# A change to a kernel

A Trainium2 kernel in raw Bass. Each change is traced through the code before it is run; then its result is given, and at the end why.

## The inputs

From the reference program:

~~~python
kernel_name = 'mk_conv_seq_d1_conv_nchw512_04e874'
_drawn_inputs = setup_inputs
def setup_inputs(seed: int = 0):
    np.random.seed(seed)
    _w = jnp.asarray
    def _rec_inputs():
        import jax
        import jax.numpy as jnp
        _gk = jax.random.key(seed)
        x = 7.22e-05 + 1 * jax.random.normal(jax.random.fold_in(_gk, 1), (16, 512, 32, 32), jnp.float32)
        return x
    x = _rec_inputs()
    def _L0_conv_setup():
        import jax, jax.numpy as jnp
        import numpy as np
        NUM_GROUPS = 32
        EPS = 1e-06
        def group_norm(x, gamma, beta):
            B, C, H, W = x.shape
            xg = x.reshape(B, NUM_GROUPS, C // NUM_GROUPS, H, W)
            mean = xg.mean(axis=(2, 3, 4), keepdims=True)
            var = xg.var(axis=(2, 3, 4), keepdims=True)
            xn = ((xg - mean) * jax.lax.rsqrt(var + EPS)).reshape(B, C, H, W)
            return xn * gamma[None, :, None, None] + beta[None, :, None, None]
        def conv1x1(x, w, b):
            return jnp.einsum('bchw,oc->bohw', x, w) + b[None, :, None, None]
        key = jax.random.key(seed)
        B, C, H, W = (16, 512, 32, 32)
        ks = jax.random.split(key, 12)
        s = 1.0 / np.sqrt(C)
        return {'x': jax.random.normal(ks[0], (B, C, H, W), dtype=jnp.float32), 'gn_gamma': jnp.ones((C,), dtype=jnp.float32), 'gn_beta': jnp.zeros((C,), dtype=jnp.float32), 'wq': jax.random.normal(ks[1], (C, C), dtype=jnp.float32) * s, 'bq': jnp.zeros((C,), dtype=jnp.float32), 'wk': jax.random.normal(ks[2], (C, C), dtype=jnp.float32) * s, 'bk': jnp.zeros((C,), dtype=jnp.float32), 'wv': jax.random.normal(ks[3], (C, C), dtype=jnp.float32) * s, 'bv': jnp.zeros((C,), dtype=jnp.float32), 'wp': jax.random.normal(ks[4], (C, C), dtype=jnp.float32) * s, 'bp': jnp.zeros((C,), dtype=jnp.float32)}
    _L0_conv_all = _L0_conv_setup()
    _L0_conv_in = {k: v for k, v in _L0_conv_all.items() if k in ('gn_gamma', 'gn_beta', 'wq', 'bq', 'wk', 'bk', 'wv', 'bv', 'wp', 'bp', )}
    del _L0_conv_all
    return {
        "x": x,
        "L0_conv_gn_gamma": _L0_conv_in["gn_gamma"],
        "L0_conv_gn_beta": _L0_conv_in["gn_beta"],
        "L0_conv_wq": _L0_conv_in["wq"],
        "L0_conv_bq": _L0_conv_in["bq"],
        "L0_conv_wk": _L0_conv_in["wk"],
        "L0_conv_bk": _L0_conv_in["bk"],
        "L0_conv_wv": _L0_conv_in["wv"],
        "L0_conv_bv": _L0_conv_in["bv"],
        "L0_conv_wp": _L0_conv_in["wp"],
        "L0_conv_bp": _L0_conv_in["bp"],
    }
def setup_inputs(seed=0):
    import zlib
    import numpy as np
    out = dict(_drawn_inputs(seed))
    spreads = {'L0_conv_gn_gamma': (1.0, 0.551),
     'L0_conv_gn_beta': (0.0, 0.1),
     'L0_conv_bq': (0.0, 0.8),
     'L0_conv_bk': (0.0, 0.8),
     'L0_conv_bv': (0.0, 0.1),
     'L0_conv_bp': (0.0, 0.1)}
    factors = {}
    for name, (base, spread) in spreads.items():
        noise = np.random.default_rng([zlib.crc32(name.encode()), seed]).standard_normal(out[name].shape)
        drawn = base * np.exp(spread * noise) if base else spread * noise
        out[name] = jnp.asarray(drawn.astype(out[name].dtype))
    for name, factor in factors.items():
        out[name] = (out[name] * factor).astype(out[name].dtype)
    return out
~~~

## The kernel

This version passes the check below. Parts that the changes do not touch are left out, as marked.

~~~python
from contextlib import ExitStack
import numpy as np
import concourse.bass as bass
from concourse import mybir
F32 = mybir.dt.float32
F32R = mybir.dt.float32r
ALU = mybir.AluOpType
# ... lines 8 to 14 stand in the diff
    NT = N // P
    HN = N // 2
    TH = NT // 2
    GROUP = C // 32
    EPS = 1e-6
    SCALE = float(C) ** -0.5
# ... lines 21 to 46 stand in the diff
    with ctx:
        def sb(name, shape, dt=F32):
            return ctx.enter_context(nc.sbuf_tensor(name, shape, dt))
        def sem(name):
            return ctx.enter_context(nc.semaphore(name))
        x_in = sb("x_in", [P, 2, N])
        xn_hi = [sb(f"xn_hi{p}", [P, KC, N], F32R) for p in range(2)]
# ... lines 54 to 70 stand in the diff
        u_bias = sb("u_bias", [P, KC])
        k_row = sb("k_row", [P, KC])
        o_bias = sb("o_bias", [P, KC])
# ... lines 74 to 77 left out
        t_bias = sb("t_bias", [P, 2, NT])
# ... lines 79 to 92 left out
        neg_shift = sb("neg_shift", [P, 2])
        row_sum = sb("row_sum", [P, 2])
        row_inv = sb("row_inv", [P, 2])
        with ExitStack() as early:
            w_q, w_k, w_v, w_pt = [early.enter_context(nc.sbuf_tensor(n, [P, KC, C], F32))
                                   for n in ("w_q", "w_k", "w_v", "w_pt")]
            x_0 = early.enter_context(nc.sbuf_tensor("x_0", [P, KC, N], F32))
            bias_dot = early.enter_context(nc.sbuf_tensor("bias_dot", [P, 3, C], F32))
        v_hi = sb("v_hi", [P, NT, C], F32R)
        v_lo = sb("v_lo", [P, NT, C], F32R)
# ... lines 103 to 122 stand in the diff
        s_uhi = sem("s_uhi")
        s_vhi = sem("s_vhi")
        s_exp = sem("s_exp")
        s_pthi = sem("s_pthi")
        s_free = sem("s_free")
        s_bias = sem("s_bias")
        s_bn = sem("s_bn")
        s_mv = sem("s_mv")
        s_mom1_hi = sem("s_mom1_hi")
        s_mom1 = sem("s_mom1")
# ... lines 133 to 136 left out
        s_mom2 = sem("s_mom2")
# ... lines 138 to 145 left out
        s_colout = sem("s_colout")
        s_max = sem("s_max")
# ... lines 148 to 153 stand in the diff
            return ap[bass.ds(b, 1), chunk * P:(chunk + 1) * P, n0:n0 + n].rearrange("a p i -> p (a i)")
        @block.sync
        def _(sp):
            def load_pair(b, pair):
                for j in range(2):
# ... lines 159 to 198 stand in the diff
            def step(instruction):
                instruction.then_inc(s_const, 1)
                done[0] += 1
# ... lines 202 to 213 stand in the diff
            pool.wait_ge(s_const, made)
            made = step(nc.gpsimd.affine_select(out=blocks, in_=blocks, compare_op=ALU.is_ge, fill=0.0, base=GROUP - 1,
                                                pattern=[[GROUP, P // GROUP], [0, GROUP]], channel_multiplier=-1))
# ... lines 217 to 219 left out
            for m in range(1 - NQ, NQ):
                made = step(nc.gpsimd.affine_select(out=diagonals, in_=diagonals, compare_op=ALU.not_equal, fill=1.0,
                                                    base=Q * m, pattern=[[-1, P]], channel_multiplier=1))
# ... lines 223 to 239 left out
        def _(pe):
            def product(acc, left_hi, left_lo, right_hi, right_lo, n, inc):
                for k in range(n):
                    nc.tensor.matmul(acc, left_hi(k), right_hi(k), start=(k == 0), stop=False)
                    nc.tensor.matmul(acc, left_hi(k), right_lo(k), start=False, stop=False)
# ... lines 245 to 282 stand in the diff
                            pix = slice(jh * HN, (jh + 1) * HN)
# ... lines 284 to 344 stand in the diff
                last.then_inc(s_acc, 1)
            pe.wait_ge(s_const, CONST_STEPS)
            pe.wait_ge(s_wq, 16)
            pe.wait_ge(s_wk, 16)
# ... lines 349 to 364 stand in the diff
                if j == 2:
# ... lines 366 to 372 stand in the diff
            body(B - 2, 0, True, False)
            body(B - 1, 1, False, False)
        @block.scalar
        def _(act):
            def split_x(b, p, chunk, src):
                act.wait_ge(s_y, KC * b + chunk + 1)
                nc.scalar.activation(xn_hi[p][:, chunk, :], src, ACT.Identity,
# ... lines 380 to 424 stand in the diff
            for g in range(KC):
                if g < 2:
# ... lines 427 to 430 left out
            for g in range(KC):
                split_u(g, *early_turn("U", g))
            for j in range(NT):
# ... lines 434 to 439 stand in the diff
            body(B - 2, 0, True, False)
            body(B - 1, 1, False, False)
        @block.vector
        def _(dve):
            def moments(src, k):
                for n in range(2):
                    last = nc.vector.bn_stats(bn[:, k, n * BN_OUT:(n + 1) * BN_OUT], src[:, n * HN:(n + 1) * HN])
                last.then_inc(s_bn, 1)
            def pair_moments(b, pair, j):
                dve.wait_ge(s_x[j], 16 * (set_of(b, pair)))
                moments(x_in[:, j, :], j)
            def aggregate(n):
                for k in range(n):
                    last = nc.vector.bn_aggr(mv[:, k, :], bn[:, k, :])
                last.then_inc(s_mv, 1)
            def split_moment(src, s, n, s_hi, s_lo):
                nc.vector.tensor_copy(mom[:, 0:n], src).then_inc(s_hi, 1)
                dve.wait_ge(s_hi, s + 1)
                nc.vector.tensor_tensor(mom[:, n:2 * n], src, mom[:, 0:n].bitcast(F32), ALU.subtract).then_inc(s_lo, 1)
            def split_mean(s, n):
                dve.wait_ge(s_mv, s + 1)
# ... lines 461 to 467 stand in the diff
                dve.wait_ge(s_free, at + 1)
                nc.vector.tensor_tensor(dev[:, 0:n], mv[:, 0:n, 0], mean[:, 0:n], ALU.subtract).then_inc(s_dev, 1)
                dve.wait_ge(s_dev, s + 1)
                nc.vector.tensor_tensor(sq[:, 0:n], dev[:, 0:n], dev[:, 0:n], ALU.mult).then_inc(s_sq, 1)
                dve.wait_ge(s_sq, s + 1)
                nc.vector.tensor_tensor(ex[:, 0:n], sq[:, 0:n], mv[:, 0:n, 1], ALU.add).then_inc(s_ex, 1)
                dve.wait_ge(s_ex, s + 1)
                split_moment(ex[:, 0:n], s, n, s_mom2_hi, s_mom2)
            def centre(s, n, k0, src):
                dve.wait_ge(s_rstd, s + 1)
                nc.vector.tensor_tensor(gain[:, 0:n], rstd[:, 0:n], vec[:, GAMMA, k0:k0 + n], ALU.mult).then_inc(s_gain, 1)
# ... lines 479 to 488 left out
            def add_kdot(b, chunk, src):
# ... lines 490 to 492 left out
                else:
                    dve.wait_ge(s_kdot, KC * b + chunk)
                    nc.vector.scalar_tensor_tensor(out=kdot[:], in0=src,
                                                   scalar=k_row[:, chunk:chunk + 1], in1=kdot[:], op0=ALU.mult,
                                                   op1=ALU.add).then_inc(s_kdot, 1)
            def partial_sums(n, src, width):
# ... lines 499 to 501 left out
                nc.vector.tensor_copy(col_hi[:, 0:width], kdot_q[:, 0:width]).then_inc(s_colhi, 1)
                dve.wait_ge(s_colhi, n + 1)
                nc.vector.tensor_tensor(col_lo[:, 0:width], kdot_q[:, 0:width], col_hi[:, 0:width].bitcast(F32),
                                        ALU.subtract).then_inc(s_collo, 1)
            def image_sums(b):
                dve.wait_ge(s_kdot, KC * b + KC)
                partial_sums(b + 2, kdot[:], N // Q)
            def read_columns(n, dst, width):
# ... lines 510 to 526 stand in the diff
                nc.vector.tensor_reduce(row_max[:, t % 2:t % 2 + 1], ps_e[:, t % 2, :], AX.X, ALU.max).then_inc(s_max, 1)
                dve.wait_ge(s_max, NT * b + t + 1)
                nc.vector.scalar_tensor_tensor(out=neg_shift[:, t % 2:t % 2 + 1], in0=row_max[:, t % 2:t % 2 + 1],
                                               scalar=t_bias[:, p, t:t + 1], in1=t_bias[:, p, t:t + 1], op0=ALU.add,
                                               op1=ALU.subtract, reverse1=True).then_inc(s_shift, 1)
            def normalise(b, t):
# ... lines 533 to 576 stand in the diff
                    centre(s, 2, 2 * pair, x_in)
                    split_x(bs, ps, 2 * pair, x_in[:, 0, :])
                for g in range(KC):
                    result(b, h, g, *at("O", h, g))
                    if stats and g == 0:
                        add_kdot(bs, 2 * pair, x_in[:, 0, :])
                        split_x(bs, ps, 2 * pair + 1, x_in[:, 1, :])
                    if stats and g == 1:
# ... lines 585 to 600 stand in the diff
                for k in range(KC):
                    if k == 0:
                        nc.vector.tensor_scalar(bias_dot[:, which, :], weight[:, 0, :], vec[:, column, 0:1], None,
                                                ALU.mult).then_inc(s_bdot, 1)
                    else:
                        dve.wait_ge(s_bdot, KC * which + k)
                        nc.vector.scalar_tensor_tensor(out=bias_dot[:, which, :], in0=weight[:, k, :],
                                                       scalar=vec[:, column, k:k + 1], in1=bias_dot[:, which, :],
                                                       op0=ALU.mult, op1=ALU.add).then_inc(s_bdot, 1)
# ... lines 610 to 637 left out
            dve.wait_ge(s_colout, 1)
            nc.vector.tensor_scalar(k_row[:], columns[:, 1, :], SCALE, None, ALU.mult).then_inc(s_bias, 1)
            nc.vector.tensor_scalar(u_bias[:], columns[:, 0, :], SCALE, None, ALU.mult).then_inc(s_bias, 1)
            nc.vector.tensor_tensor(k_tmp[:, 0, :], vec[:, BQ, :], vec[:, BK, :], ALU.mult).then_inc(s_bias, 1)
            dve.wait_ge(s_bias, 1)
            nc.vector.tensor_tensor(k_tmp[:, 1, :], k_row[:], vec[:, BETA, :], ALU.mult).then_inc(s_bias, 1)
            dve.wait_ge(s_bias, 4)
            nc.vector.tensor_reduce(k_sum[:], k_tmp[:], AX.X, ALU.add).then_inc(s_bias, 1)
            dve.wait_ge(s_bias, 5)
            nc.vector.scalar_tensor_tensor(out=k_const[:], in0=k_sum[:, 0:1], scalar=SCALE, in1=k_sum[:, 1:2],
                                           op0=ALU.mult, op1=ALU.add).then_inc(s_bias, 1)
            split_weight(m_hi, m_lo, 2, 1.0, KC + 2, *early_turn("M", 2))
# ... lines 650 to 661 stand in the diff
            aggregate(2)
            split_mean(1, 2)
            read_columns(1, columns[:, 0, :], KC)
            dve.wait_ge(s_colout, 2)
# ... lines 666 to 672 stand in the diff
                    spread(1, 2, *early_turn("S1", 1))
                if j == 4:
                    image_sums(0)
                if j == 5:
                    gathered(var, 2, *early_turn("S2", 1))
            centre(1, 2, 0, x_in)
            read_columns(2, t_bias[:, 0, :], NT)
# ... lines 680 to 685 stand in the diff
            body(B - 2, 0, True, False)
            body(B - 1, 1, False, False)
def kernel(**inputs):
# ... lines 689 to 694 left out
    arrays = {
# ... lines 696 to 700 left out
        "vecs": np.ascontiguousarray(np.stack(columns, axis=1)),
    }
# ... lines 703 to 708 stand in the diff
~~~

## The check

Each version is built for the chip and then run in the instruction-level simulator with its race detector on. The run must end, and the outputs must be finite and agree with the reference within bounds. A version can fail by a data race, a semaphore race, a deadlock, NaN or inf, wrong values, a read of memory that it has not written, or a refusal by the build. The simulator fills memory that was never written with NaN and refuses most reads of bytes that still belong to an earlier tile.

## Change 1, to the kernel above

~~~diff
--- before.py
+++ after.py
@@ -8,7 +8,7 @@
 ACT = mybir.ActivationFunctionType
 AX = mybir.AxisListType
 GAMMA, BETA, BQ, BK, BV, BP = range(6)
-def build(nc, x, wq, wk, wv, wpt, vecs, out):
+def build(nc, x, wq, wk, wv, wpt, vecs, scratch, out):
     B, C, N = x.shape
     P = 128
     KC = C // P
@@ -21,26 +21,27 @@
     BN_OUT = 6
     Q = 32
     NQ = P // Q
-    CONST_STEPS = 17
+    CONST_STEPS = 15
+    BANKS = 4
     def image_turns(has_next, has_next2):
-        return ([("S1", 0), ("S2", 0)] * has_next + [("U", 1, g) for g in range(KC)] + [("O", 0, g) for g in range(KC)]
-                + [("S1", 1), ("S2", 1)] * has_next2
-                + [("U", 0, g) for g in range(KC)] * has_next + [("O", 1, g) for g in range(KC)]
-                + [("V", j) for j in range(NT)] * has_next)
+        return ([("U", 1, 0), ("U", 1, 1)] + [("S1", 0)] * has_next + [("U", 1, 2), ("U", 1, 3)] + [("S2", 0)] * has_next
+                + [("O", 0, g) for g in range(KC)]
+                + [("U", 0, 0), ("U", 0, 1)] * has_next + [("S1", 1)] * has_next2 + [("U", 0, 2), ("U", 0, 3)] * has_next
+                + [("S2", 1)] * has_next2 + [("O", 1, g) for g in range(KC)] + [("V", j) for j in range(NT)] * has_next)
     TURNS = len(image_turns(True, True))
     FIRST = {what: n for n, what in enumerate(
         [("G", 0), ("G", 1), ("G", 2), ("S1", 0), ("G", 3), ("S2", 0)] + [("M", g) for g in range(KC)]
         + [("U", g) for g in range(KC)] + [("V", 0), ("V", 1), ("V", 2), ("S1", 1), ("V", 3), ("V", 4), ("V", 5),
                                            ("S2", 1), ("V", 6), ("V", 7)])}
-    assert TURNS % 2 == 0 and len(FIRST) % 2 == 0
+    assert TURNS % BANKS == 0 and len(FIRST) % BANKS == 0
     def turns(b, has_next=True, has_next2=True):
         start = len(FIRST) + TURNS * b
         if isinstance(b, int) and b == B - 1:
             start += len(image_turns(True, False)) - TURNS
         table = {what: n for n, what in enumerate(image_turns(has_next, has_next2))}
-        return lambda *what: (start + table[what], table[what] % 2)
+        return lambda *what: (start + table[what], table[what] % BANKS)
     def early_turn(*what):
-        return FIRST[what], FIRST[what] % 2
+        return FIRST[what], FIRST[what] % BANKS
     def set_of(b, pair):
         return 2 * b + pair - 1
     ctx = ExitStack()
@@ -54,17 +55,18 @@
         xn_lo = [sb(f"xn_lo{p}", [P, KC, N], F32R) for p in range(2)]
         u_hi = sb("u_hi", [P, KC, HN], F32R)
         u_lo = sb("u_lo", [P, KC, HN], F32R)
-        prob = sb("prob", [P, 2, N])
+        prob = sb("prob", [P, N])
+        blocks_out = sb("blocks_out", [P, NQ, NT, Q])
+        blocks_in = sb("blocks_in", [P, NQ, NT, Q])
         g_hi = sb("g_hi", [P, KC, C], F32R)
         g_lo = sb("g_lo", [P, KC, C], F32R)
         m_hi = sb("m_hi", [P, KC, C], F32R)
         m_lo = sb("m_lo", [P, KC, C], F32R)
-        res = sb("res", [P, KC, HN])
+        res = sb("res", [P, 2, HN])
         kdot = sb("kdot", [P, N])
         kdot_q = sb("kdot_q", [P, N // Q])
         col_hi = sb("col_hi", [P, N // Q], F32R)
         col_lo = sb("col_lo", [P, N // Q], F32R)
-        ident = sb("ident", [P, P])
         avg = sb("avg", [P, P], F32R)
         same = sb("same", [P, P], F32R)
         vec = sb("vec", [P, 6, KC])
@@ -103,20 +105,20 @@
         pt_hi = sb("pt_hi", [P, NT, HN], F32R)
         pt_lo = sb("pt_lo", [P, NT, HN], F32R)
         ps_e = ctx.enter_context(nc.psum_tensor("ps_e", [P, 2, N], F32))
-        ps_t = ctx.enter_context(nc.psum_tensor("ps_t", [P, N], F32))
-        ps_a = ctx.enter_context(nc.psum_tensor("ps_a", [P, 2, HN], F32))
+        ps_a = ctx.enter_context(nc.psum_tensor("ps_a", [P, BANKS, HN], F32))
         s_vec = sem("s_vec")
         s_wq, s_wk, s_wv, s_wpt = sem("s_wq"), sem("s_wk"), sem("s_wv"), sem("s_wpt")
         s_x0 = [sem(f"s_x0{k}") for k in range(KC)]
         s_x = [sem(f"s_x{j}") for j in range(2)]
-        s_res = [sem(f"s_res{g}") for g in range(KC)]
-        s_out = [sem(f"s_out{g}") for g in range(KC)]
+        s_res = [sem(f"s_res{g}") for g in range(2)]
+        s_out = [sem(f"s_out{g}") for g in range(2)]
+        s_spill = sem("s_spill")
+        s_fetch = sem("s_fetch")
         s_const = sem("s_const")
         s_var_eps = sem("s_var_eps")
         s_rstd = sem("s_rstd")
         s_acc = sem("s_acc")
         s_e = sem("s_e")
-        s_t = sem("s_t")
         s_col = sem("s_col")
         s_whi = sem("s_whi")
         s_xhi = sem("s_xhi")
@@ -148,6 +150,7 @@
         s_shift = sem("s_shift")
         s_inv = sem("s_inv")
         s_p = sem("s_p")
+        s_blocks = sem("s_blocks")
         s_ptlo = sem("s_ptlo")
         block = ctx.enter_context(nc.Block())
         def image_rows(ap, b, chunk, n0, n):
@@ -159,40 +162,69 @@
                     if not (isinstance(b, int) and b == 1 and pair == 0):
                         sp.wait_ge(s_kdot, KC * b + 2 * pair + j - 1)
                     sp.dma_start(x_in[:, j, :], image_rows(x, b, 2 * pair + j, 0, N)).then_inc(s_x[j], 16)
-            def load_residual(b, h):
+            def load_residual(b, h, g):
+                n = 2 * b + h
+                if not (isinstance(b, int) and b == 0 and h == 0 and g < 2):
+                    sp.wait_ge(s_out[g % 2], 16 * (2 * n + g // 2))
+                sp.dma_start(res[:, g % 2, :], image_rows(x, b, g, h * HN, HN)).then_inc(s_res[g % 2], 16)
+            def store(b, h, g, at):
+                sp.wait_ge(s_free, at("O", h, g)[0] + 1)
+                sp.dma_start(image_rows(out, b, g, h * HN, HN), res[:, g % 2, :]).then_inc(s_out[g % 2], 16)
+            def spill(b, t):
+                tiles, spilled = NT * b + t, 16 * NQ * (NT * b + t + 1)
+                if not isinstance(b, int):
+                    tiles, spilled = nc.sync.snap(tiles), nc.sync.snap(spilled)
+                sp.wait_ge(s_blocks, NT * b + t + 1)
+                for q in range(NQ):
+                    sp.dma_start(scratch[t, :, :, q, :].rearrange("r b e -> b r e"),
+                                 blocks_out[q * Q:(q + 1) * Q, :, :, :].rearrange("b r t a -> b r (t a)")
+                                 ).then_inc(s_spill, 16)
+                return t, tiles, spilled
+            def fetch(t, tiles, spilled):
+                sp.wait_ge(s_spill, spilled)
+                if not (isinstance(tiles, int) and tiles == 0):
+                    sp.wait_ge(s_ptlo, tiles)
+                sp.dma_start(blocks_in[:].rearrange("p q t a -> p (q t a)"),
+                             scratch[t].rearrange("r b q e -> (r b) (q e)")).then_inc(s_fetch, 16)
+            def half(b, h, at, tiles, load):
+                for n, (bt, t) in enumerate(tiles):
+                    counts = spill(bt, t)
+                    if n < 3:
+                        fetch(*counts)
                 for g in range(KC):
-                    if not (isinstance(b, int) and b == 0 and h == 0):
-                        sp.wait_ge(s_out[g], 16 * (2 * b + h))
-                    sp.dma_start(res[:, g, :], image_rows(x, b, g, h * HN, HN)).then_inc(s_res[g], 16)
-            def store(b, h, at):
-                for g in range(KC):
-                    sp.wait_ge(s_free, at("O", h, g)[0] + 1)
-                    sp.dma_start(image_rows(out, b, g, h * HN, HN), res[:, g, :]).then_inc(s_out[g], 16)
+                    store(b, h, g, at)
+                    if g < 2:
+                        load_residual(b, h, g + 2)
+                if len(tiles) == 4:
+                    fetch(*counts)
+                if load:
+                    load_pair(*load)
             def body(b, has_next, has_next2):
                 at = turns(b, has_next, has_next2)
-                store(b, 0, at)
-                if has_next2:
-                    load_pair(b + 2, 0)
-                load_residual(b, 1)
-                store(b, 1, at)
-                if has_next2:
-                    load_pair(b + 2, 1)
+                half(b, 0, at, [(b, 2), (b, 3), (b, 4), (b, 5)], (b + 2, 0) if has_next2 else None)
+                for g in range(2):
+                    load_residual(b, 1, g)
+                half(b, 1, at, [(b, 6), (b, 7)] + [(b + 1, 0), (b + 1, 1)] * has_next, (b + 2, 1) if has_next2 else None)
                 if has_next:
-                    load_residual(b + 1, 0)
+                    for g in range(2):
+                        load_residual(b + 1, 0, g)
             sp.dma_start(vec[:], vecs).then_inc(s_vec, 16)
             sp.dma_start(w_q[:], wq.rearrange("(k p) c -> p k c", p=P)).then_inc(s_wq, 16)
             for k in range(KC):
                 sp.dma_start(x_0[:, k, :], image_rows(x, 0, k, 0, N)).then_inc(s_x0[k], 16)
             load_pair(1, 0)
-            load_residual(0, 0)
+            for g in range(2):
+                load_residual(0, 0, g)
             load_pair(1, 1)
+            for t in range(2):
+                fetch(*spill(0, t))
             with nc.sync.Fori(0, B // 2 - 1) as i:
                 for p in range(2):
                     body(2 * i + p, True, True)
             body(B - 2, True, False)
             body(B - 1, False, False)
-            for g in range(KC):
-                sp.wait_ge(s_out[g], 16 * 2 * B)
+            for g in range(2):
+                sp.wait_ge(s_out[g], 16 * 4 * B)
         @block.gpsimd
         def _(pool):
             done = [0]
@@ -202,12 +234,9 @@
                 return done[0]
             step(nc.gpsimd.memset(eps[:], EPS))
             step(nc.gpsimd.memset(half_neg[:], -0.5))
-            step(nc.gpsimd.memset(ident[:], 0.0))
             step(nc.gpsimd.memset(kdot[:, 0:P], 1.0 / GROUP))
             made = step(nc.gpsimd.memset(kdot[:, P:2 * P], 0.0))
             pool.wait_ge(s_const, made)
-            step(nc.gpsimd.affine_select(out=ident[:], in_=ident[:], compare_op=ALU.not_equal, fill=1.0, base=0,
-                                         pattern=[[-1, P]], channel_multiplier=1))
             blocks = kdot[:, 0:P].rearrange("p (g c) -> p g c", c=GROUP)
             made = step(nc.gpsimd.affine_select(out=blocks, in_=blocks, compare_op=ALU.is_ge, fill=0.0, base=0,
                                                 pattern=[[-GROUP, P // GROUP], [0, GROUP]], channel_multiplier=1))
@@ -245,38 +274,44 @@
                     last = nc.tensor.matmul(acc, left_lo(k), right_hi(k), start=False, stop=(k == n - 1))
                 last.then_inc(inc, 1)
             def bank(index):
-                return ps_a[:, index % 2, :]
+                return ps_a[:, index, :]
             def u_turn(b, p, h, g, at, index):
                 pe.wait_ge(s_xlo, KC * b + KC)
-                pe.wait_ge(s_free, at - 1)
+                pe.wait_ge(s_free, at - BANKS + 1)
                 cols = slice(g * P, (g + 1) * P)
                 pix = slice(h * HN, (h + 1) * HN)
                 product(bank(index), lambda k: g_hi[:, k, cols], lambda k: g_lo[:, k, cols],
                         lambda k: xn_hi[p][:, k, pix], lambda k: xn_lo[p][:, k, pix], KC, s_acc)
             def v_turn(p, j, at, index):
-                pe.wait_ge(s_free, at - 1)
+                pe.wait_ge(s_free, at - BANKS + 1)
                 pix = slice(j * P, (j + 1) * P)
                 product(bank(index), lambda k: xn_hi[p][:, k, pix], lambda k: xn_lo[p][:, k, pix],
                         lambda k: m_hi[:, k, :], lambda k: m_lo[:, k, :], KC, s_acc)
             def o_turn(b, h, g, at, index):
                 pe.wait_ge(s_ptlo, NT * b + TH * h + TH)
-                pe.wait_ge(s_free, at - 1)
+                pe.wait_ge(s_free, at - BANKS + 1)
                 cols = slice(g * P, (g + 1) * P)
                 product(bank(index), lambda j: v_hi[:, j, cols], lambda j: v_lo[:, j, cols],
                         lambda j: pt_hi[:, j, :], lambda j: pt_lo[:, j, :], NT, s_acc)
             def column_sums(n, width):
                 pe.wait_ge(s_collo, n + 1)
-                if isinstance(n, int) and n:
-                    pe.wait_ge(s_colout, n)
-                nc.tensor.matmul(ps_t[:, 0:width], same[:], col_hi[:, 0:width], start=True, stop=False)
-                nc.tensor.matmul(ps_t[:, 0:width], same[:], col_lo[:, 0:width], start=False, stop=True).then_inc(s_col, 1)
+                out_ps = ps_e[:, 0, 0:width]
+                nc.tensor.matmul(out_ps, same[:], col_hi[:, 0:width], start=True, stop=False)
+                nc.tensor.matmul(out_ps, same[:], col_lo[:, 0:width], start=False, stop=True).then_inc(s_col, 1)
             def average(waited, s, n, at, index):
                 pe.wait_ge(waited, s + 1)
-                pe.wait_ge(s_free, at - 1)
+                if not isinstance(at, int) or at >= BANKS:
+                    pe.wait_ge(s_free, at - BANKS + 1)
                 nc.tensor.matmul(bank(index)[:, 0:2 * n], avg[:], mom[:, 0:2 * n], start=True, stop=True).then_inc(s_acc, 1)
-            def scores(b, p, t):
+            def scores(b, p, t, u_turns=None):
+                if t == 0:
+                    pe.wait_ge(s_colout, b + 3)
+                if not (isinstance(b, int) and b == 0 and t < 2):
+                    pe.wait_ge(s_exp, NT * b + t - 1)
                 tile = slice(t % TH * P, (t % TH + 1) * P)
                 for k in range(KC):
+                    if u_turns:
+                        pe.wait_ge(s_free, u_turns[k] + 1)
                     for left, right, start, stop in ((u_hi, xn_hi[p], k == 0, False), (u_hi, xn_lo[p], False, False),
                                                      (u_lo, xn_hi[p], False, k == KC - 1)):
                         for jh in range(2):
@@ -284,61 +319,42 @@
                             last = nc.tensor.matmul(ps_e[:, t % 2, pix], left[:, k, tile], right[:, k, pix],
                                                     start=start, stop=stop)
                 last.then_inc(s_e, 1)
-            def transposes(b, t):
-                pe.wait_ge(s_p, NT * b + t + 1)
-                if t % TH:
-                    pe.wait_ge(s_ptlo, NT * b + t)
-                for j in range(NT):
-                    cols = slice(j * P, (j + 1) * P)
-                    last = nc.tensor.transpose(ps_t[:, cols], prob[:, t % 2, cols], ident[:])
-                last.then_inc(s_t, 1)
             def body(b, p, has_next, has_next2):
                 at = turns(b, has_next, has_next2)
-                scores(b, p, 0)
-                scores(b, p, 1)
-                transposes(b, 0)
                 scores(b, p, 2)
-                transposes(b, 1)
-                if has_next:
-                    average(s_mom1, set_of(b + 1, 1), 2, *at("S1", 0))
                 scores(b, p, 3)
-                transposes(b, 2)
+                for g in range(KC):
+                    u_turn(b, p, 1, g, *at("U", 1, g))
+                    if has_next and g == 1:
+                        average(s_mom1, set_of(b + 1, 1), 2, *at("S1", 0))
+                scores(b, p, 4, [at("U", 1, g)[0] for g in range(KC)])
                 if has_next:
                     average(s_mom2, set_of(b + 1, 1), 2, *at("S2", 0))
-                for g in range(KC):
-                    u_turn(b, p, 1, g, *at("U", 1, g))
-                    if g == KC - 2:
-                        transposes(b, 3)
+                scores(b, p, 5)
                 for g in range(KC):
                     o_turn(b, 0, g, *at("O", 0, g))
-                scores(b, p, 4)
+                scores(b, p, 6)
+                scores(b, p, 7)
                 if has_next:
-                    column_sums(b + 3, N // Q)
-                scores(b, p, 5)
-                if has_next:
-                    pe.wait_ge(s_colout, b + 4)
-                transposes(b, 4)
-                scores(b, p, 6)
-                transposes(b, 5)
-                if has_next2:
-                    average(s_mom1, set_of(b + 2, 0), 2, *at("S1", 1))
-                scores(b, p, 7)
-                transposes(b, 6)
-                if has_next2:
-                    average(s_mom2, set_of(b + 2, 0), 2, *at("S2", 1))
-                for g in range(KC):
-                    if has_next:
+                    for g in range(KC):
                         u_turn(b + 1, 1 - p, 0, g, *at("U", 0, g))
-                    if g == KC - 2:
-                        transposes(b, 7)
+                        if has_next2 and g == 1:
+                            average(s_mom1, set_of(b + 2, 0), 2, *at("S1", 1))
+                        if g == 2:
+                            pe.wait_ge(s_exp, NT * b + NT - 1)
+                            column_sums(b + 3, N // Q)
+                    scores(b + 1, 1 - p, 0, [at("U", 0, g)[0] for g in range(KC)])
+                    if has_next2:
+                        average(s_mom2, set_of(b + 2, 0), 2, *at("S2", 1))
+                    scores(b + 1, 1 - p, 1)
                 for g in range(KC):
                     o_turn(b, 1, g, *at("O", 1, g))
                 if has_next:
                     for j in range(NT):
                         v_turn(1 - p, j, *at("V", j))
-            def weight_product(left, right, g, index):
-                if index >= 2:
-                    pe.wait_ge(s_free, index - 1)
+            def weight_product(left, right, g, at, index):
+                if at >= BANKS:
+                    pe.wait_ge(s_free, at - BANKS + 1)
                 for k in range(KC):
                     last = nc.tensor.matmul(bank(index), left[:, k, g * P:(g + 1) * P], right[:, k, :],
                                             start=(k == 0), stop=(k == KC - 1))
@@ -349,16 +365,17 @@
             for g in range(KC):
                 if g == 3:
                     average(s_mom1, 0, KC, *early_turn("S1", 0))
-                weight_product(w_q, w_k, g, FIRST[("G", g)])
+                weight_product(w_q, w_k, g, *early_turn("G", g))
             average(s_mom2, 0, KC, *early_turn("S2", 0))
             pe.wait_ge(s_wv, 16)
             pe.wait_ge(s_wpt, 16)
             for g in range(KC):
-                weight_product(w_v, w_pt, g, FIRST[("M", g)])
+                weight_product(w_v, w_pt, g, *early_turn("M", g))
                 if g == 1:
                     column_sums(0, 2 * C // Q)
             for g in range(KC):
                 u_turn(0, 0, 0, g, *early_turn("U", g))
+            pe.wait_ge(s_colout, 1)
             column_sums(1, C // Q)
             for j in range(NT):
                 v_turn(0, j, *early_turn("V", j))
@@ -366,7 +383,10 @@
                     average(s_mom1, 1, 2, *early_turn("S1", 1))
                 if j == 5:
                     average(s_mom2, 1, 2, *early_turn("S2", 1))
+            pe.wait_ge(s_colout, 2)
             column_sums(2, N // Q)
+            scores(0, 0, 0)
+            scores(0, 0, 1)
             with nc.tensor.Fori(0, B // 2 - 1) as i:
                 for p in range(2):
                     body(2 * i + p, p, True, True)
@@ -380,45 +400,55 @@
                                      bias=vec[:, BETA, chunk:chunk + 1]).then_inc(s_xhi, 1)
             def split_u(g, at, index):
                 act.wait_ge(s_acc, at + 1)
-                nc.scalar.activation(u_hi[:, g, :], ps_a[:, index % 2, :], ACT.Identity,
+                nc.scalar.activation(u_hi[:, g, :], ps_a[:, index, :], ACT.Identity,
                                      bias=u_bias[:, g:g + 1]).then_inc(s_uhi, 1)
             def split_v(j, at, index):
                 act.wait_ge(s_acc, at + 1)
-                nc.scalar.activation(v_hi[:, j, :], ps_a[:, index % 2, :], ACT.Copy).then_inc(s_vhi, 1)
+                nc.scalar.activation(v_hi[:, j, :], ps_a[:, index, :], ACT.Copy).then_inc(s_vhi, 1)
             def exponent(b, t):
                 act.wait_ge(s_shift, NT * b + t + 1)
-                nc.scalar.activation(prob[:, t % 2, :], ps_e[:, t % 2, :], ACT.Exp, bias=neg_shift[:, t % 2:t % 2 + 1],
+                nc.scalar.activation(prob[:], ps_e[:, t % 2, :], ACT.Exp, bias=neg_shift[:, t % 2:t % 2 + 1],
                                      accum_out=row_sum[:, t % 2:t % 2 + 1]).then_inc(s_exp, 1)
             def split_pt(b, t):
-                act.wait_ge(s_t, NT * b + t + 1)
+                act.wait_ge(s_fetch, 16 * (NT * b + t + 1))
                 cols = slice(t % TH * P, (t % TH + 1) * P)
-                nc.scalar.activation(pt_hi[:, :, cols], ps_t[:].rearrange("p (j i) -> p j i", i=P),
-                                     ACT.Copy).then_inc(s_pthi, 1)
-            def half(b, h, at, u_half, u_turns, chunks):
-                for t in range(TH * h, TH * h + TH):
-                    if t % TH:
-                        split_pt(b, t - 1)
-                    exponent(b, t)
+                nc.scalar.activation(pt_hi[:, :, cols].rearrange("p t (q a) -> p t q a", a=Q),
+                                     blocks_in[:].rearrange("p q t a -> p t q a"), ACT.Copy).then_inc(s_pthi, 1)
+            def half(b, h, at, tiles, next_split, u_turns, chunks):
+                if next_split:
+                    split_pt(*next_split)
+                exponent(*tiles[0])
+                exponent(*tiles[1])
                 for g in range(KC):
+                    if g == KC - 1:
+                        split_pt(*tiles[0])
                     if u_turns:
-                        split_u(g, *at("U", u_half, g))
-                    if g == KC - 2:
-                        split_pt(b, TH * h + TH - 1)
+                        split_u(g, *at("U", 1 - h, g))
+                split_pt(*tiles[1])
+                for tile in tiles[2:]:
+                    exponent(*tile)
                 for bx, px, chunk in chunks:
                     split_x(bx, px, chunk, x_in[:, chunk % 2, :])
+                act.wait_ge(s_acc, at("O", h, KC - 1)[0] + 1)
+                if len(tiles) == 4:
+                    split_pt(*tiles[2])
             def body(b, p, has_next, has_next2):
                 at = turns(b, has_next, has_next2)
-                half(b, 0, at, 1, True, [(b + 1, 1 - p, c) for c in (2, 3)] if has_next else [])
-                half(b, 1, at, 0, has_next, [(b + 2, p, c) for c in (0, 1)] if has_next2 else [])
+                half(b, 0, at, [(b, 2), (b, 3), (b, 4), (b, 5)], None, True,
+                     [(b + 1, 1 - p, c) for c in (2, 3)] if has_next else [])
+                half(b, 1, at, [(b, 6), (b, 7)] + [(b + 1, 0), (b + 1, 1)] * has_next, (b, 5), has_next,
+                     [(b + 2, p, c) for c in (0, 1)] if has_next2 else [])
                 if has_next:
                     for j in range(NT):
                         split_v(j, *at("V", j))
+                        if j == 1:
+                            split_pt(b + 1, 1)
             act.dma_start(w_k[:], wk.rearrange("(k p) c -> p k c", p=P)).then_inc(s_wk, 16)
             act.dma_start(w_v[:], wv.rearrange("(k p) c -> p k c", p=P)).then_inc(s_wv, 16)
             act.dma_start(w_pt[:], wpt.rearrange("(k p) c -> p k c", p=P)).then_inc(s_wpt, 16)
             def split_weight(dst, g, scale, at, index):
                 act.wait_ge(s_acc, at + 1)
-                nc.scalar.activation(dst[:, g, :], ps_a[:, index % 2, :], ACT.Copy, scale=scale).then_inc(s_whi, 1)
+                nc.scalar.activation(dst[:, g, :], ps_a[:, index, :], ACT.Copy, scale=scale).then_inc(s_whi, 1)
             for g in range(KC):
                 split_weight(g_hi, g, SCALE, *early_turn("G", g))
             act.wait_ge(s_vec, 16)
@@ -434,6 +464,10 @@
                 split_v(j, *early_turn("V", j))
             for j in range(2):
                 split_x(1, 1, j, x_in[:, j, :])
+            exponent(0, 0)
+            exponent(0, 1)
+            split_pt(0, 0)
+            split_pt(0, 1)
             with nc.scalar.Fori(0, B // 2 - 1) as i:
                 for p in range(2):
                     body(2 * i + p, p, True, True)
@@ -461,7 +495,7 @@
                 split_moment(mv[:, 0:n, 0], s, n, s_mom1_hi, s_mom1)
             def gathered(dst, n, at, index):
                 dve.wait_ge(s_acc, at + 1)
-                nc.vector.tensor_reduce(dst[:, 0:n], ps_a[:, index % 2, 0:2 * n].rearrange("p (s k) -> p k s", s=2),
+                nc.vector.tensor_reduce(dst[:, 0:n], ps_a[:, index, 0:2 * n].rearrange("p (s k) -> p k s", s=2),
                                         AX.X, ALU.add).then_inc(s_free, 1)
             def spread(s, n, at, index):
                 gathered(mean, n, at, index)
@@ -510,17 +544,17 @@
                 dve.wait_ge(s_col, n + 1)
                 for q in range(NQ):
                     rows = slice(q * Q, (q + 1) * Q)
-                    last = nc.vector.tensor_copy(dst[rows, :], ps_t[rows, 0:NQ * width].rearrange(
+                    last = nc.vector.tensor_copy(dst[rows, :], ps_e[rows, 0, 0:NQ * width].rearrange(
                         "p (j q) -> p j q", q=NQ)[:, :, q])
                 last.then_inc(s_colout, 1)
             def split_u(b, h, g, index):
                 dve.wait_ge(s_uhi, 2 * KC * b + KC * h + g + 1)
-                nc.vector.scalar_tensor_tensor(out=u_lo[:, g, :], in0=ps_a[:, index % 2, :], scalar=u_bias[:, g:g + 1],
+                nc.vector.scalar_tensor_tensor(out=u_lo[:, g, :], in0=ps_a[:, index, :], scalar=u_bias[:, g:g + 1],
                                                in1=u_hi[:, g, :].bitcast(F32), op0=ALU.add,
                                                op1=ALU.subtract).then_inc(s_free, 1)
             def split_v(b, j, index):
                 dve.wait_ge(s_vhi, NT * b + j + 1)
-                nc.vector.tensor_tensor(v_lo[:, j, :], ps_a[:, index % 2, :], v_hi[:, j, :].bitcast(F32),
+                nc.vector.tensor_tensor(v_lo[:, j, :], ps_a[:, index, :], v_hi[:, j, :].bitcast(F32),
                                         ALU.subtract).then_inc(s_free, 1)
             def shift(b, p, t):
                 dve.wait_ge(s_e, NT * b + t + 1)
@@ -533,44 +567,64 @@
                 dve.wait_ge(s_exp, NT * b + t + 1)
                 nc.vector.reciprocal(row_inv[:, t % 2:t % 2 + 1], row_sum[:, t % 2:t % 2 + 1]).then_inc(s_inv, 1)
                 dve.wait_ge(s_inv, NT * b + t + 1)
-                nc.vector.tensor_scalar(prob[:, t % 2, :], prob[:, t % 2, :], row_inv[:, t % 2:t % 2 + 1], None,
-                                        ALU.mult).then_inc(s_p, 1)
+                nc.vector.tensor_scalar(prob[:], prob[:], row_inv[:, t % 2:t % 2 + 1], None, ALU.mult).then_inc(s_p, 1)
+            def transpose_blocks(b, t):
+                if not (isinstance(b, int) and b == 0 and t == 0):
+                    dve.wait_ge(s_spill, 16 * NQ * (NT * b + t))
+                dve.wait_ge(s_p, NT * b + t + 1)
+                nc.vector.transpose(blocks_out[:].rearrange("p q t a -> p t q a"),
+                                    prob[:].rearrange("p (t q a) -> p t q a", q=NQ, a=Q)).then_inc(s_blocks, 1)
             def split_pt(b, t):
                 dve.wait_ge(s_pthi, NT * b + t + 1)
                 cols = slice(t % TH * P, (t % TH + 1) * P)
-                nc.vector.tensor_tensor(pt_lo[:, :, cols], ps_t[:].rearrange("p (j i) -> p j i", i=P),
-                                        pt_hi[:, :, cols].bitcast(F32), ALU.subtract).then_inc(s_ptlo, 1)
+                nc.vector.tensor_tensor(pt_lo[:, :, cols].rearrange("p t (q a) -> p t q a", a=Q),
+                                        blocks_in[:].rearrange("p q t a -> p t q a"),
+                                        pt_hi[:, :, cols].rearrange("p t (q a) -> p t q a", a=Q).bitcast(F32),
+                                        ALU.subtract).then_inc(s_ptlo, 1)
             def result(b, h, g, at, index):
                 dve.wait_ge(s_acc, at + 1)
-                dve.wait_ge(s_res[g], 16 * (2 * b + h + 1))
-                nc.vector.scalar_tensor_tensor(out=res[:, g, :], in0=ps_a[:, index % 2, :], scalar=o_bias[:, g:g + 1],
-                                               in1=res[:, g, :], op0=ALU.add, op1=ALU.add).then_inc(s_free, 1)
-            def half(b, p, h, at, stats, u_of, keys):
+                dve.wait_ge(s_res[g % 2], 16 * (4 * b + 2 * h + g // 2 + 1))
+                nc.vector.scalar_tensor_tensor(out=res[:, g % 2, :], in0=ps_a[:, index, :], scalar=o_bias[:, g:g + 1],
+                                               in1=res[:, g % 2, :], op0=ALU.add, op1=ALU.add).then_inc(s_free, 1)
+            def half(b, p, h, at, tiles, next_split, stats, u_of):
                 s = set_of(*stats) if stats else None
-                for n in range(TH):
-                    t = TH * h + n
-                    shift(b, p, t)
-                    if n:
-                        split_pt(b, t - 1)
-                    if stats and n < 2:
-                        pair_moments(*stats, n)
-                    if stats and n == 1:
-                        dve.wait_ge(s_bn, 2 * s + 4)
-                    if stats and n == 3:
+                def softmax(n, split=None, moment=None):
+                    bt, pt, t = tiles[n]
+                    shift(bt, pt, t)
+                    if split:
+                        split_pt(*split)
+                    if moment is not None:
+                        pair_moments(*stats, moment)
+                        if moment == 1:
+                            dve.wait_ge(s_bn, 2 * s + 4)
+                    normalise(bt, t)
+                    return bt, t
+                transpose_blocks(*softmax(0, split=next_split, moment=0 if stats else None))
+                last = softmax(1, moment=1 if stats else None)
+                if stats:
+                    aggregate(2)
+                    split_mean(s, 2)
+                if u_of:
+                    split_u(*u_of, 0, at("U", 1 - h, 0)[1])
+                transpose_blocks(*last)
+                if u_of:
+                    split_u(*u_of, 1, at("U", 1 - h, 1)[1])
+                if stats:
+                    spread(s, 2, *at("S1", h))
+                if u_of:
+                    split_u(*u_of, 2, at("U", 1 - h, 2)[1])
+                    if h == 1:
+                        read_columns(b + 3, t_bias[:, 1 - p, :], NT)
+                split_pt(tiles[0][0], tiles[0][2])
+                if u_of:
+                    split_u(*u_of, 3, at("U", 1 - h, 3)[1])
+                if len(tiles) == 4:
+                    transpose_blocks(*softmax(2, split=(tiles[1][0], tiles[1][2])))
+                    if stats:
                         gathered(var, 2, *at("S2", h))
-                    normalise(b, t)
-                    if keys and n == 0:
-                        read_columns(b + 3, t_bias[:, 1 - p, :], NT)
-                    if stats and n == 1:
-                        aggregate(2)
-                        split_mean(s, 2)
-                    if stats and n == 2:
-                        spread(s, 2, *at("S1", h))
-                for g in range(KC):
-                    if u_of:
-                        split_u(*u_of, g, at("U", 1 - h, g)[1])
-                    if g == KC - 2:
-                        split_pt(b, TH * h + TH - 1)
+                    transpose_blocks(*softmax(3))
+                else:
+                    split_pt(tiles[1][0], tiles[1][2])
                 if stats:
                     bs, pair = stats
                     ps = (1 - p) if h == 0 else p
@@ -585,16 +639,21 @@
                         add_kdot(bs, 2 * pair + 1, x_in[:, 1, :])
                     if stats and g == 2 and pair == 1:
                         image_sums(bs)
+                if len(tiles) == 4:
+                    split_pt(tiles[2][0], tiles[2][2])
             def body(b, p, has_next, has_next2):
                 at = turns(b, has_next, has_next2)
-                half(b, p, 0, at, (b + 1, 1) if has_next else None, (b, 1), False)
-                half(b, p, 1, at, (b + 2, 0) if has_next2 else None, (b + 1, 0) if has_next else None, has_next)
+                half(b, p, 0, at, [(b, p, t) for t in (2, 3, 4, 5)], None, (b + 1, 1) if has_next else None, (b, 1))
+                half(b, p, 1, at, [(b, p, 6), (b, p, 7)] + [(b + 1, 1 - p, 0), (b + 1, 1 - p, 1)] * has_next, (b, 5),
+                     (b + 2, 0) if has_next2 else None, (b + 1, 0) if has_next else None)
                 if has_next:
                     for j in range(NT):
                         split_v(b + 1, j, at("V", j)[1])
+                        if j == 1:
+                            split_pt(b + 1, 1)
             def split_weight(dst_hi, dst_lo, g, scale, n, at, index):
                 dve.wait_ge(s_whi, n + 1)
-                nc.vector.scalar_tensor_tensor(out=dst_lo[:, g, :], in0=ps_a[:, index % 2, :], scalar=scale,
+                nc.vector.scalar_tensor_tensor(out=dst_lo[:, g, :], in0=ps_a[:, index, :], scalar=scale,
                                                in1=dst_hi[:, g, :].bitcast(F32), op0=ALU.mult,
                                                op1=ALU.subtract).then_inc(s_free, 1)
             def bias_product(which, weight, column):
@@ -650,12 +709,12 @@
             split_weight(m_hi, m_lo, 3, 1.0, KC + 3, *early_turn("M", 3))
             dve.wait_ge(s_wpt, 16)
             bias_product(2, w_pt, BV)
-            split_u(0, 0, 0, FIRST[("U", 0)])
-            split_u(0, 0, 1, FIRST[("U", 1)])
+            split_u(0, 0, 0, early_turn("U", 0)[1])
+            split_u(0, 0, 1, early_turn("U", 1)[1])
             dve.wait_ge(s_bdot, 3 * KC)
             partial_sums(1, bias_dot[:, 2, :], C // Q)
-            split_u(0, 0, 2, FIRST[("U", 2)])
-            split_u(0, 0, 3, FIRST[("U", 3)])
+            split_u(0, 0, 2, early_turn("U", 2)[1])
+            split_u(0, 0, 3, early_turn("U", 3)[1])
             for j in range(2):
                 pair_moments(1, 0, j)
             dve.wait_ge(s_bn, KC + 2)
@@ -666,7 +725,7 @@
             nc.vector.tensor_tensor(o_bias[:], columns[:, 0, :], vec[:, BP, :], ALU.add).then_inc(s_bias, 1)
             dve.wait_ge(s_bias, 6)
             for j in range(NT):
-                split_v(0, j, FIRST[("V", j)])
+                split_v(0, j, early_turn("V", j)[1])
                 if j < KC:
                     add_kdot(0, j, x_0[:, j, :])
                 if j == 2:
@@ -680,6 +739,12 @@
             for j in range(2):
                 split_x(1, 1, j, x_in[:, j, :])
                 add_kdot(1, j, x_in[:, j, :])
+            for t in range(2):
+                shift(0, 0, t)
+                normalise(0, t)
+                transpose_blocks(0, t)
+            for t in range(2):
+                split_pt(0, t)
             with nc.vector.Fori(0, B // 2 - 1) as i:
                 for p in range(2):
                     body(2 * i + p, p, True, True)
@@ -703,6 +768,7 @@
     nc = bacc.Bacc("TRN2", target_bir_lowering=False, num_devices=1)
     args = [nc.dram_tensor(n, a.shape, mybir.dt.from_np(a.dtype), kind="ExternalInput").ap() for n, a in arrays.items()]
     out = nc.dram_tensor("out", (b, c, h * w), F32, kind="ExternalOutput").ap()
-    build(nc, *args, out)
+    scratch = nc.dram_tensor("scratch", (h * w // 128, 4, 32, 4, h * w // 4), F32, kind="Internal").ap()
+    build(nc, *args, scratch, out)
     result = run_bass_kernel_spmd(nc, [arrays], core_ids=[0])
     return result.results[0]["out"].reshape(b, c, h, w)
~~~

### Trace

1. The diff, in order.
- `build` gains `scratch`. `CONST_STEPS` goes 17 to 15. `BANKS = 4`. `image_turns` is reordered, and the assert, `turns` and `early_turn` use `% BANKS`.
- SBUF: `prob` becomes single; `blocks_out` and `blocks_in` are added; `res` halves; `ident` goes.
- PSUM: `ps_t` goes and `ps_a` has four banks.
- Semaphores: `s_res` and `s_out` have two entries; `s_spill`, `s_fetch` and `s_blocks` are new; `s_t` goes.
- SP: new `load_residual`, `store`, `spill`, `fetch`, `half`.
- Pool: two `ident` steps are removed.
- PE: the free wait becomes `at - BANKS + 1`; column sums move into `ps_e` slot 0; scores 0 and 1 of the next image move ahead; the transposes are gone.
- ACT and DVE: `half` takes tile lists; `transpose_blocks` is added; `split_pt` reads `blocks_in`.
- Host: an internal DRAM `scratch`.

2. Space. Per partition, `prob` drops 4 KiB, `res` drops 4 KiB, `ident` drops 0.5 KiB, and the two block buffers add 4 KiB each, so SBUF shrinks by 0.5 KiB. PSUM: `ps_e` is 8 KiB (four banks) and `ps_a` is 4 x 2 KiB, eight banks in all. Both fit. Removing two Pool steps matches 17 to 15.

3. Does the round trip give the transpose? Block transposition gives `blocks_out[q*32+j, r, t', a] = prob[q*32+a, t'*128+r*32+j]`. Spill `q` puts it at `scratch[t, r, j, q, (t' a)]`. Fetch reads partition `r*32+j`, free `(q, t', a)`. `split_pt` writes it to `pt[:, t', q*32+a]`. That is prob transposed, and the 32x32 block limit of the Vector transpose is respected. SBUF partitions come from dim 0 on both DMA sides.

4. DMA counts. Four spills share `s_spill`, and `spilled` is 64*(8b+t+1), the total of all four. The next tile's spills follow `s_blocks`, and `transpose_blocks` first waits `s_spill` for 64*(8b+t). No later DMA can fill the count. `fetch` waits `s_ptlo` at 8b+t, so both readers of `blocks_in` are done with tile t-1. The reuse of `scratch[t]` one image later lies behind many `s_ptlo` waits, each of which follows `s_fetch`.

5. Can the single `prob` be overwritten early? `exponent(t+1)` waits for `s_shift`, and `shift(t+1)` comes after `transpose_blocks(t)` on the Vector queue in every path: in `half`, `softmax(2)` comes after `transpose_blocks(*last)`, and the prologue runs shift, normalise, transpose per tile. The strict FIFO covers it.

6. Column sums in `ps_e` slot 0. In the body, `s_exp >= 8b+7` means tile 6, the last slot-0 tile, has been exponentiated. `scores(b+1, ., 0)` waits `s_colout >= b+4`, after `read_columns(b+3)`. In the prologue sums 1 and 2 wait for `s_colout` 1 and 2, and scores 0 waits for 3. Ordered.

7. Deadlock? SP in half 0: spills and fetches 2, 3, 4, spill 5, stores, fetch 5. Fetch 4 needs `s_ptlo >= 8b+4`, given by the split of tile 3 inside DVE `softmax(2)`. O turns need that same value. Fetch 5 needs tile 4's split, which DVE does after the four results. The residual reload g+2 follows `store(g)`, whose `s_free` comes from result g. No cycle appears. Final `s_out` is 16*64: two stores per half per entry over 32 halves is 64. `s_res` for b, h, g is 4b+2h+g//2+1, which also matches.

8. Overwrites by the new order. ACT writes `u_hi` of half 1 after an `s_acc` from a U turn that PE issues behind `scores(b, ., 3)`; matmuls complete in order. `split_pt(b, 4)` waits for the last O turn on ACT, and DVE's copy follows its fourth result. Both close.

9. Turn order on DVE. Half 0 frees U, U, S1, U, U, S2, O x4; half 1 the same, then V x8. This equals `image_turns`, so `s_free` counts turns correctly. Full length is 4+2+4+4+2+4+8 = 28, and `FIRST` has 6+4+4+10 = 24; both divide by 4, so the assert holds.

10. Does `table[what] % BANKS` stay in step with the absolute turn? It needs every image's start to be a multiple of 4. For b = 14, start = 24 + 28*14 = 416, a multiple of 4. That image runs with `has_next2` false, so its list has 26 entries and ends at turn 441. For b = 15 the code sets `start += len(image_turns(True, False)) - TURNS`: 24 + 420 - 2 = 442, and 442 % 4 = 2. The assert does not look at 26. With two banks 26 was even and this was harmless.

11. Follow turn 442, `("U", 1, 0)` of image 15: bank 0. Its wait is `s_free >= 442 - 3 = 439`, so turns up to 438 are freed. But image 14's V6 is entry 24, turn 440, bank 0, and V7 is entry 25, turn 441, bank 1. Turn 438 (V4) used bank 2. So the wait guards the wrong bank: V6 in bank 0 needs `s_free >= 441`. Turn 443 goes to bank 1 with `s_free >= 440`, while V7 there needs 442.

12. Is V6's reading ordered by anything else on PE? After `v_turn` 7 (wait 438), the PE runs `scores(15, 1, 2)`, waiting `s_exp >= 8*15+1`, and `scores(15, 1, 3)`, waiting `s_exp >= 122`. These are the exponents of tiles 0 and 1 of image 15, which ACT does in half 1 of image 14, before any `split_v`. Then `u_turn` waits `s_xlo >= 64`, met in image 14's half 0. None of them follows ACT `split_v(6)` or DVE `split_v(15, 6)`. The first matmul of turn 442 may write bank 0 while V6's `v_hi` activation or `v_lo` subtraction reads it. Two engines on one bank and quadrant is also the collision that the Trainium skill's PSUM page describes.

13. Could it only be a matter of timing? Two score tiles, 48 matmuls of 512 columns, stand between, so the readers probably finish first and values would likely be right. Still no semaphore orders the pair, and a detector that goes by ordering reports it. Turns 444 and 445 reuse banks 2 and 3, last used at 438 and 439, with waits 441 and 442, so they are covered.

14. Weighing. The round trip, the counts, space and waits hold. The fault is the bank phase in the last image: start 442 is not a multiple of 4, so U turns 442 and 443 write banks whose V6 and V7 readers nothing orders before them. Forecast: a data race on `ps_a` in image 15. The remaining doubt is whether the detector looks only at actual overlap in time.

Verdict before the run: it fails with a data race (chance of passing: 12 in 100).

### Result

The version failed with a data race.

~~~text
PsumBankConflict: PSUM bank conflict (core 0): PE WRITE(ps_a) and the earlier Activation READ(ps_a) both use PSUM bank 4, partitions 0-31, and nothing orders them: the earlier instruction is Activation instruction #570 and engine PE is only synchronized with Activation instructions through #568.
Prior Instruction I-4146 : ACT Activation wait:S[s_acc]>=441 out=[dt.float32r@v_hi_set+3072:[[4096, 128], [1, 512]]] in=[dt.float32@ps_a_set:[[2048, 128], [1, 512]], 0, 1, 0] func=ActivationFunctionType.Copy  update:S[s_vhi]++1
Current Instruction I-3315 :  PE Matmult wait:S[s_free]>=439 out=[dt.float32@ps_a_set:[[2048, 128], [1, 512]]] in=[dt.float32r@xn_hi1_set+512:[[4096, 128], [1, 512]], dt.float32r@g_hi_set:[[2048, 128], [1, 128]]] start_tensor_calc=True stop_tensor_calc=False tile_size=(128, 128) tile_position=(0, 0) 
~~~

## Trying a fix

Steps 10 to 12 found this fault. The PE's wait `s_free>=439` belongs to turn 442; the Activation's `s_acc>=441` and `v_hi_set+3072` mark V6, turn 440. Both use PSUM bank 4, bank 0 of `ps_a`. The repair must put image 15's phase of 2 into its bank index.

~~~diff
--- before.py
+++ after.py
@@ -37,8 +37,10 @@
     def turns(b, has_next=True, has_next2=True):
         start = len(FIRST) + TURNS * b
+        phase = 0
         if isinstance(b, int) and b == B - 1:
             start += len(image_turns(True, False)) - TURNS
+            phase = start % BANKS
         table = {what: n for n, what in enumerate(image_turns(has_next, has_next2))}
-        return lambda *what: (start + table[what], table[what] % BANKS)
+        return lambda *what: (start + table[what], (table[what] + phase) % BANKS)
     def early_turn(*what):
         return FIRST[what], FIRST[what] % BANKS
~~~

Turn 442 moves to bank 2, last used by turn 438, which `s_free >= 439` covers. Every later turn of image 15 likewise follows its bank's reader. PE, ACT and DVE take the index from the same table, so they stay together, and no count or space changes. The remaining risk is a second fault in the last image or in the final values, which the race report hid; the trace's other checks make that unlikely. Chance of passing: 88 in 100.

The patched version passed the check.

The patched version passed, which bears out the cause as tried. The patch cures the fault: only image 15's bank indices move, no wait is added, and four banks and the new order stay. It gives up nothing of the change. `phase` comes from `start`, so the printed lines show no other place to mend. The phase is not the only possible repair, as "must" said: by the counts, waits for `s_free >= 441` at turn 442 and `s_free >= 442` at turn 443 would also order the two pairs. The patched version was not run on a chip.

## Why change 1 failed

The rule comes from the code: `at - BANKS + 1` guards a bank only if equal banks lie at least four turns apart. The passing kernel used two banks, and the shortened list's 26 turns are even, which protected these lines.

The Trainium skill's PSUM page makes simultaneous access to one bank and quadrant by two engines a hardware error. 48 score matmuls precede the write on PE, so actual overlap on a chip is not settled.

The trace in hindsight. The forecast was right. Step 10 decided it, and steps 11 and 12 named the pair. The result settles step 14's doubt: the checker goes by ordering. The second pair that step 11 named, turn 443 against V7 at turn 441 in index 1, was not reported before the stop; the patched version lacks it, since turn 443 moves to index 3, last used by turn 439, which its wait for 440 covers.

To carry over. When a ring of banks grows and the bank comes from a per-image index while the wait comes from an absolute turn, check that equal banks lie at least the ring size apart across every image boundary, including the one after a shortened list. They do when every start leaves the same remainder by the ring size, or when that remainder is added to the index. An assert on the full length does not cover the shortened list.
